# A change to a kernel

A Trainium2 kernel in Tile. Each change is traced through the code before it is run; then its result is given, and at the end why.

## The inputs

From the reference program:

~~~python
kernel_name = 'mk_seq_preln_d1_jaxref_r4_762ed8'
~~~

The reference program's inputs, by name, type and shape:

~~~text
L0_attn_x: float32 [8, 512, 256]
L0_attn_fWin: float32 [256, 1160]
L0_attn_fconvw: float32 [4, 1, 640]
L0_attn_fconvb: float32 [640]
L0_attn_fdtb: float32 [8]
L0_attn_fAlog: float32 [8]
L0_attn_fD: float32 [8]
L0_attn_fnormw: float32 [512]
L0_attn_fWout: float32 [512, 256]
L0_attn_bWin: float32 [256, 1160]
L0_attn_bconvw: float32 [4, 1, 640]
L0_attn_bconvb: float32 [640]
L0_attn_bdtb: float32 [8]
L0_attn_bAlog: float32 [8]
L0_attn_bD: float32 [8]
L0_attn_bnormw: float32 [512]
L0_attn_bWout: float32 [512, 256]
L0_attn_Wo: float32 [512, 256]
L0_attn_bo: float32 [256]
L0_ffn_W: float32 [256, 256]
L0_ffn_b: float32 [256]
L0_ffn_V_r: float32 [256, 32]
L0_ffn_C: float32 [256, 32]
~~~

## The kernel

This version passes the check below. Parts that the changes do not touch are left out, as marked.

~~~python
from contextlib import ExitStack
import concourse.bass as bass
import concourse.tile as tile
from concourse import mybir
from concourse.masks import make_identity
from concourse._compat import with_exitstack
F32 = mybir.dt.float32
AF = mybir.ActivationFunctionType
ALU = mybir.AluOpType
PSUM = bass.MemoryType.PSUM
DRAM = bass.MemoryType.DRAM
P = 128
NB, L, DM = 8, 512, 256
NC = L // P
DI = 512
NS = 64
NH, HD = 8, 64
NK = DM // P
NBLK = DI // P
DPROJ = 2 * DI + 2 * NS + NH
XBC0, DT0 = DI, 2 * DI + 2 * NS
NSG = 2
R = 32
EPS = 1e-5
# ... lines 25 to 42 left out
):
# ... lines 44 to 46 left out
    def pin():
        for i in traced[pinned["upto"]:]:
            if i.engine in pinned:
                tc.add_manual_dep(
                    i, pinned[i.engine].name,
                    mybir.DependencyInfo(mybir.DependencyClass.NoSync, mybir.DependencyReason.DATA),
                    reason="order",
                )
            pinned[i.engine] = i
        pinned["upto"] = len(traced)
    pe, dve, act, pool, sp = nc.tensor, nc.vector, nc.scalar, nc.gpsimd, nc.sync
    const = ctx.enter_context(tc.tile_pool(name="const", bufs=1))
    dram = ctx.enter_context(tc.tile_pool(name="dram", bufs=2, space=DRAM))
    p_seed = ctx.enter_context(tc.tile_pool(name="p_seed", bufs=1, space=PSUM))
    p_proj = ctx.enter_context(tc.tile_pool(name="p_proj", bufs=3, space=PSUM))
    p_tr = ctx.enter_context(tc.tile_pool(name="p_tr", bufs=2, space=PSUM))
    p_y = ctx.enter_context(tc.tile_pool(name="p_y", bufs=2, space=PSUM))
    xin = ctx.enter_context(tc.tile_pool(name="xin", bufs=2))
    seqp = ctx.enter_context(tc.tile_pool(name="seq", bufs=2))
    small = ctx.enter_context(tc.tile_pool(name="small", bufs=2))
    convp = ctx.enter_context(tc.tile_pool(name="conv", bufs=2))
    chp = ctx.enter_context(tc.tile_pool(name="chunk", bufs=2))
    outp = ctx.enter_context(tc.tile_pool(name="outp", bufs=2))
    def ps(p, shape, name):
        return p.tile(shape, F32, name=name, tag=p.name)
    xt = {}
    def load(b, chunks=1):
        xt[b] = xin.tile([P, NC, DM], F32, name=f"x_{b}", tag="x")
        for c in range(0, NC, NC // chunks):
            cs = slice(c, c + NC // chunks)
            sp.dma_start(out=xt[b][:, cs], in_=x[b].rearrange("(c p) d -> p c d", p=P)[:, cs])
    win_sb = const.tile([P, 2, NK, DT0], F32, name="win_sb")
    wdt = const.tile([P, NK, 2, 56], F32, name="wdt")
    conv_sb = const.tile([P, 2, NBLK + 1, 5], F32, name="conv_sb")
    normw_sb = const.tile([P, 2, NBLK], F32, name="normw_sb")
    bo_sb = const.tile([P, DM], F32, name="bo_sb")
    bf_sb = const.tile([P, DM], F32, name="bf_sb")
    dcol = const.tile([P, 2, NBLK], F32, name="dcol")
    dtb_col = const.tile([P, 1], F32, name="dtb_col")
    a_col = const.tile([P, 1], F32, name="a_col")
    def load_win(d, cols):
        sp.dma_start(out=win_sb[:, d, :, cols], in_=win[d].rearrange("(k p) n -> p k n", p=P)[:, :, cols])
    load(0, NC)
    for d in range(2):
        act.dma_start(out=conv_sb[:, d], in_=conv[d].rearrange("(k p) j -> p k j", p=P))
    load_win(0, slice(XBC0, DT0))
    load(1)
    load_win(1, slice(XBC0, DT0))
    pool.memset(wdt, 0.0)
    for d in range(2):
# ... lines 97 to 100 left out
        rows = slice(d * 64, (d + 1) * 64)
# ... lines 102 to 105 left out
    wd2 = const.tile([P, NK, 32], F32, name="wd2")
# ... lines 107 to 115 left out
        for two in range(2):
# ... lines 117 to 120 left out
    ident = const.tile([P, P], F32, name="ident")
    make_identity(nc, ident)
    seed = p_seed.tile([P, NC * P], F32, name="seed")
    zeros = const.tile([P, 1], F32, name="zeros")
    pool.memset(zeros, 0.0)
    neghalf = const.tile([P, NC], F32, name="neghalf")
    pool.memset(neghalf, -0.5)
    eps_col = const.tile([P, 1], F32, name="eps_col")
    pool.memset(eps_col, EPS / P)
    upto = const.tile([P, P + 1], F32, name="upto")
    pool.memset(upto, 1.0)
    onward = const.tile([P, P + 1], F32, name="onward")
    pool.memset(onward, 1.0)
    samed = const.tile([P, P], F32, name="samed")
# ... lines 135 to 137 left out
    fold = const.tile([P, 64], F32, name="fold")
    pool.tensor_tensor(fold, ident[:, :64], ident[:, 64:], ALU.add)
    wy = const.tile([P, 2, NBLK, DM], F32, name="wy")
    wf = const.tile([P, NK, DM], F32, name="wf")
    staged = {}
    def load_weights():
        for d in range(2):
            wot = chp.tile([P, NK, DI], F32, name=f"wot{d}", tag="lam", bufs=6)
            sp.dma_start(out=wot, in_=wout_t[d].rearrange("(k p) n -> p k n", p=P))
            wo_sb = chp.tile([P, NK, DM], F32, name=f"wo_sb{d}", tag="yg", bufs=12)
            sp.dma_start(out=wo_sb, in_=wo[d * DM:(d + 1) * DM].rearrange("(k p) n -> p k n", p=P))
            staged[d] = wot, wo_sb
        wt_sb = chp.tile([P, NK, DM], F32, name="wt_sb", tag="yg", bufs=12)
        sp.dma_start(out=wt_sb, in_=w_t.rearrange("(k p) n -> p k n", p=P))
        vt_sb = outp.tile([R, DM], F32, name="vt_sb", tag="xh2")
        sp.dma_start(out=vt_sb, in_=v_t)
        ct_sb = outp.tile([R, DM], F32, name="ct_sb", tag="xh2")
# ... lines 155 to 157 left out
        sp.dma_start(out=bf_sb, in_=b_ffn.to_broadcast([P, DM]))
    def prepare_wy(d, blks, aside=False):
        wot, wo_sb = staged[d]
        pw = ps(p_y, [P, 2, DM], f"pwy_{d}_{blks[0]}")
        for j, blk in enumerate(blks):
            for k in range(NK):
                pe.matmul(
                    pw[:, j, :], lhsT=wot[:, k, blk * P:(blk + 1) * P], rhs=wo_sb[:, k, :],
                    start=(k == 0), stop=(k == NK - 1),
                )
        for j, blk in enumerate(blks):
            to, scale = wy[:, d, blk, :], normw_sb[:, d, blk:blk + 1]
            if aside:
                act.activation(to, pw[:, j, :], AF.Copy, scale=scale)
            else:
                dve.tensor_scalar(to, pw[:, j, :], scale, None, ALU.mult)
    def prepare_wf():
        wt_sb, vt_sb, ct_sb = staged["ffn"]
        for k in range(NK):
            pw = ps(p_y, [P, DM], f"pwf_{k}")
            pe.matmul(pw, lhsT=vt_sb[:, k * P:(k + 1) * P], rhs=ct_sb, start=True, stop=True)
            dve.tensor_tensor(wf[:, k, :], pw, wt_sb[:, k, :], ALU.add)
    def statistics(src, n, name, only=None, mv=None):
        if mv is None:
            mv = small.tile([P, n, 2], F32, name=f"{name}_mv", tag=f"mv{n}")
        for c in range(n) if only is None else only:
            st = small.tile([P, 6], F32, name=f"{name}_st{c}", tag="st", bufs=4)
            dve.bn_stats(st, src[:, c, :])
            dve.bn_aggr(mv[:, c, :], st)
        return mv
    def inverse(mv, n, name):
        rs = small.tile([P, n], F32, name=f"{name}_rs", tag=f"lnrs{n}")
        pool.tensor_scalar(rs, mv[:, :, 1], 1.0, EPS, ALU.mult, ALU.add)
        pool.tensor_tensor(rs, rs, neghalf[:, :n], ALU.pow)
        return rs
    def scales(mv, n, name):
        rs = inverse(mv, n, name)
        nm = small.tile([P, n], F32, name=f"{name}_nm", tag=f"lnnm{n}")
        pool.tensor_tensor(nm, mv[:, :, 0], rs, ALU.mult)
        pool.tensor_scalar(nm, nm, -1.0, None, ALU.mult)
        return rs, nm
    seq = {b: {} for b in range(NB)}
    def stats1(b, c0):
        seq[b]["mv"] = statistics(xt[b], NC, f"ln1_{b}", range(c0, c0 + 2), seq[b].get("mv"))
    def scales1(b):
        seq[b]["rsnm"] = scales(seq[b].pop("mv"), NC, f"ln1_{b}")
    def norm1(b):
        rs, nm = seq[b].pop("rsnm")
        for c in range(NC):
            act.activation(
                xt[b][:, c, :], xt[b][:, c, :], AF.Identity, bias=nm[:, c:c + 1], scale=rs[:, c:c + 1]
            )
    def turn1(b, k):
        if k == 0:
            seq[b]["xhT"] = seqp.tile([P, NK, L], F32, name=f"xhT_{b}", tag="xhT", bufs=3)
        pt = ps(p_tr, [P, L], f"pxh_{b}_{k}")
        for c in range(NC):
            pe.transpose(pt[:, c * P:(c + 1) * P], xt[b][:, c, k * P:(k + 1) * P], ident)
        act.copy(seq[b]["xhT"][:, k, :], pt)
        if k == NK - 1:
            xt.pop(b)
    def sm(name, b0, shape=(P, P), bufs=1):
        return small.tile(list(shape), F32, name=f"{name}_{b0}", tag=name, bufs=bufs)
    F, W = slice(0, 64), slice(64, P)
    def softplus_v(b0, of):
        v, e = sm("v", b0) if b0 == 0 else of, sm("e", b0)
        act.activation(v, of, AF.Identity, bias=dtb_col[:, 0:1])
        act.activation(e, v, AF.Abs)
        act.activation(e, e, AF.Exp, scale=-1.0)
        return v, e
    def steps_raw(b0):
        half = L // 2
# ... lines 230 to 238 left out
        raw = convp.tile([P, half], F32, name=f"raw_{b0}", tag="raw", bufs=1)
        act.copy(raw, pd)
        rows = sm("v", b0)
        for d in range(2):
            for n, (i, j) in enumerate(quarters):
                for c in range(NC // 2):
                    r, o = d * 64 + ((j * (NC // 2) + c) * NSG + i) * NH, 32 * n + d * NH
                    sp.dma_start(out=rows[r:r + NH, :], in_=raw[o:o + NH, c * P:(c + 1) * P])
        return rows
    def steps_direct(pd, b0, i):
        for c in range(NC // 2):
            o = 24 - (c * NSG + i) * NH
            for k in range(NK):
                for n in range(4):
                    d, j = divmod(n, 2)
                    at = (j * (NC // 2) + c) * P
                    pe.matmul(
                        pd[32 * n:32 * (n + 1), :], lhsT=wdt[:, k, d, o:o + 32],
                        rhs=seq[b0 + i]["xhT"][:, k, at:at + P],
                        start=(i == 0 and c == 0 and k == 0), stop=(i == NSG - 1 and c == NC // 2 - 1 and k == NK - 1),
                        skip_group_check=True, tile_position=(0, 32 * n),
                    )
    class Steps:
        def __init__(self, b0, v, e):
            self.b0, self.v, self.e = b0, v, e
            self.r, self.dt = (sm(k, b0) for k in ("r", "dt"))
        def ratio(m):
            pzu = ps(p_proj if m.b0 else p_tr, [P, 2, P], f"pzu_{m.b0}")
            m.z, m.u = pzu[:, 0, :], pzu[:, 1, :]
            dve.tensor_scalar(m.z, m.e, 2.0, None, ALU.add)
            dve.reciprocal(m.r, m.z)
            dve.tensor_tensor(m.e, m.e, m.r, ALU.mult)
            dve.tensor_tensor(m.u, m.e, m.e, ALU.mult)
        def series(m):
            pol, u = m.r, m.u
            dve.tensor_scalar(pol, u, 1.0 / (2 * LOG1P_TERMS - 1), None, ALU.mult)
            for j in range(LOG1P_TERMS - 2, 0, -1):
                dve.scalar_tensor_tensor(pol, pol, 1.0 / (2 * j + 1), u, ALU.add, ALU.mult)
            dve.scalar_tensor_tensor(m.z, pol, 1.0, m.e, ALU.add, ALU.mult)
            dve.tensor_scalar(m.dt, m.v, 0.0, None, ALU.max)
            dve.scalar_tensor_tensor(m.dt, m.z, 2.0, m.dt, ALU.mult, ALU.add)
            dve.tensor_scalar(m.r, m.dt, a_col[:, 0:1], -1e30, ALU.mult, ALU.max)
        def exponential(m):
            m.da = m.v
            act.activation(m.da, m.r, AF.Exp)
        def decays(m):
            da = m.da
            dve.tensor_tensor_scan(upto[:, 1:], da, zeros.to_broadcast([P, P]), 1.0, ALU.mult, ALU.add)
            dve.tensor_tensor_scan(onward[:, P - 1::-1], da[:, ::-1], zeros.to_broadcast([P, P]), 1.0, ALU.mult, ALU.add)
            dve.memset(da[F, 0:1], 0.0)
            dve.memset(da[W, P - 1:P], 0.0)
            g = {}
            g["dat"] = dram.tile([P, P], F32, name=f"dat_{m.b0}", tag="dat")
            g["dec"] = dram.tile([P, P], F32, name=f"dec_{m.b0}", tag="dec")
# ... lines 293 to 297 left out
        def weigh(m):
            wl = m.e
            pool.tensor_tensor(wl[F], onward[F, 1:], m.dt[F], ALU.mult)
            pool.tensor_tensor(wl[W], upto[W, :P], m.dt[W], ALU.mult)
            seq[m.b0]["g"]["rows"] = m.dt, wl
    def steps_last(b0):
        g = seq[b0]["g"]
        last = g["last"] = sm("last", b0, (P, 64))
        act.activation(last[F], fold[F], AF.Copy, scale=upto[F, P:])
        act.activation(last[W], fold[W], AF.Copy, scale=onward[W, 0:1])
    def steps_by_token(b0):
        g = seq[b0]["g"]
        dt, wl = g.pop("rows")
        pt = ps(p_tr, [P, 2, P], f"pdw_{b0}")
        pe.transpose(pt[:, 0, :], dt, ident)
        pe.transpose(pt[:, 1, :], wl, ident)
        g["dw"] = sm("dw", b0, (P, 2, P), bufs=2)
        act.copy(g["dw"], pt)
    def steps_total(b0):
        g = seq[b0]["g"]
        pt = ps(p_tr, [P, NC, NSG * NH], f"ptot_{b0}")
        pe.matmul(pt.rearrange("p c j -> p (c j)"), lhsT=samed, rhs=g.pop("last"), start=True, stop=True)
        g["tot"] = sm("tot", b0, (P, NC, NSG * NH), bufs=2)
        act.copy(g["tot"][F], pt[F])
        act.copy(g["tot"][W], pt[W, ::-1, :])
    class Block:
        def __init__(self, b, d, blk):
            self.b, self.d, self.blk, self.s = b, d, blk, seq[b]
        def project(self, pool_of=None):
            b, d, blk, s = self.b, self.d, self.blk, self.s
            if ("xc", d) not in s and blk < NBLK:
                s["xc", d] = seqp.tile([P, NBLK, L], F32, name=f"xc_{b}_{d}", tag="xc", bufs=4)
            c0 = XBC0 + blk * P
            pp = self.pp = ps(pool_of or p_proj, [P, L], f"pp_{b}_{d}_{blk}")
            for k in range(NK):
                pe.matmul(
                    pp, lhsT=win_sb[:, d, k, c0:c0 + P], rhs=s["xhT"][:, k, :],
                    start=(k == 0), stop=(k == NK - 1),
                )
            if blk == NBLK:
                self.acc = convp.tile([P, L], F32, name=f"acc_{b}_{d}", tag="acc")
            else:
                self.acc = s["xc", d][:, blk, :]
            self.w = conv_sb[:, d, blk, :]
        def tap(self):
            act.activation(self.acc, self.pp, AF.Identity, bias=self.w[:, 4:5], scale=self.w[:, 3:4])
        def convolve(self):
            for j in range(1, 4):
                to, of = slice(j, L), slice(0, L - j)
                if self.d:
                    to, of = of, to
                dve.scalar_tensor_tensor(
                    self.acc[:, to], self.pp[:, of], self.w[:, 3 - j:4 - j], self.acc[:, to],
                    ALU.mult, ALU.add,
                )
        def convolve_aside(self):
            for j in range(1, 4):
                to, of = slice(j, L), slice(0, L - j)
                if self.d:
                    to, of = of, to
                tmp = chp.tile([P, L], F32, name=f"tmp_{self.b}_{self.d}_{self.blk}_{j}", tag="yg", bufs=12)
                act.activation(tmp[:, to], self.pp[:, of], AF.Copy, scale=self.w[:, 3 - j:4 - j])
                pool.tensor_tensor(self.acc[:, to], self.acc[:, to], tmp[:, to], ALU.add)
        def silu(self):
            b, d, s = self.b, self.d, self.s
            if self.blk < NBLK:
                act.activation(self.acc, self.acc, AF.Silu)
                return
            if "bb" not in s:
                s["bb"] = seqp.tile([P, NC, P], F32, name=f"bb_{b}", tag="bb")
                s["cc"] = seqp.tile([P, NC, P], F32, name=f"cc_{b}", tag="cc")
            bs, cs = slice(0, NS), slice(NS, P)
            for to, rows in ((s["bb"], bs), (s["cc"], cs)):
                half = to[d * NS:(d + 1) * NS]
                act.activation(
                    half if d == 0 else half[:, ::-1, :],
                    self.acc[rows, :].rearrange("p (c t) -> p c t", c=NC), AF.Silu,
                )
    def tokenwise_b(b, pool_of=None):
        s = seq[b]
        pt = ps(pool_of or p_tr, [P, NC, P], f"pbn_{b}")
        for c in range(NC - 1):
            pe.transpose(pt[:, c, :], s["bb"][:, c, :], ident)
        s["bn"] = seqp.tile([P, NC - 1, P], F32, name=f"bn_{b}", tag="bn")
        act.copy(s["bn"], pt[:, :NC - 1, :])
    def hb(ap):
        return ap.rearrange("p (h e) -> p h e", h=NH)
    class Gates:
        def __init__(self, b, c2):
            self.s, self.name, self.pz = seq[b], f"{b}_{c2}", {}
            self.c0 = (2 * c2, NC - 2 - 2 * c2)
            self.s["gates", c2] = self
            self.sz = chp.tile([P, 2, NBLK, 2, P], F32, name=f"sz_{self.name}", tag="sz")
        def of(self, d, second):
            return self.sz[:, d, :, second, :]
        def project(self, d, half):
            cols = slice(self.c0[d] * P, (self.c0[d] + 2) * P)
            pz = self.pz[d, half] = ps(p_proj, [P, 2, 2 * P], f"pz_{self.name}_{d}_{half}")
            for j in range(2):
                blk = 2 * half + j
                for k in range(NK):
                    pe.matmul(
                        pz[:, j, :], lhsT=win_sb[:, d, k, blk * P:(blk + 1) * P],
                        rhs=self.s["xhT"][:, k, cols], start=(k == 0), stop=(k == NK - 1),
                    )
        def silu(self, d, half):
            pz = self.pz.pop((d, half))
            to = self.sz[:, d, 2 * half:2 * half + 2]
            act.activation(
                to if d == 0 else to[:, :, ::-1, :], pz.rearrange("p b (c t) -> p b c t", c=2), AF.Silu
            )
        def project_one(self, d, second):
            n = self.c0[d] + (second if d == 0 else 1 - second)
            pz = self.pz[d, second] = ps(p_proj, [P, NBLK, P], f"pz_{self.name}_{d}_{second}")
            for blk in range(NBLK):
                for k in range(NK):
                    pe.matmul(
                        pz[:, blk, :], lhsT=win_sb[:, d, k, blk * P:(blk + 1) * P],
                        rhs=self.s["xhT"][:, k, n * P:(n + 1) * P], start=(k == 0), stop=(k == NK - 1),
                    )
        def silu_one(self, d, second):
            act.activation(self.of(d, second), self.pz.pop((d, second)), AF.Silu)
    class Pair:
        def __init__(self, b, c):
            self.b, self.c, self.s = b, c, seq[b]
            self.cn = (c, NC - 1 - c)
            self.tcol = [slice(n * P, (n + 1) * P) for n in self.cn]
            self.name = f"{b}_{c}"
            self.r0 = [d * 64 + (n * NSG + self.s["i"]) * NH for d, n in enumerate(self.cn)]
            self.xdt, self.xw = {}, {}
        def tile(self, tag, shape, bufs=2, d=""):
            return chp.tile(list(shape), F32, name=f"{tag}_{self.name}_{d}", tag=tag, bufs=bufs)
        def fetch(m):
            m.lam = [m.tile("lam", (P, NH, P), 6, d) for d in range(2)]
            for d in range(2):
                sp.dma_start(out=m.lam[d].rearrange("p h t -> p (h t)"), in_=m.spread("dat", d, P))
        def fetch_dec(m):
            if m.c:
                m.dec = m.tile("dec", (P, NH, P))
                for d in range(2):
                    sp.dma_start(
                        out=m.dec[d * NS:(d + 1) * NS].rearrange("p h t -> p (h t)"),
                        in_=m.spread("dec", d, NS),
                    )
        def spread(m, key, d, rows):
            of = m.s["g"][key][m.r0[d]:m.r0[d] + NH, :]
            return of.rearrange("h t -> (h t)").unsqueeze(0).to_broadcast([rows, NH * P])
        def scale_c(m):
            if m.c:
                pool.tensor_tensor(
                    m.dec, m.dec, m.s["cc"][:, m.c, :].unsqueeze(1).to_broadcast([P, NH, P]), ALU.mult
                )
        def scan(m, d):
            for a in range(2):
                lam = m.lam[d].rearrange("p (a h) t -> p a (h t)", a=2)[:, a, :]
                sd = seed
                if d:
                    lam, sd = lam[:, ::-1], seed[:, ::-1]
                dve.tensor_tensor_scan(lam, lam, sd, 0.0, ALU.mult, ALU.add)
        def silu_x(m, d):
            x = m.s["xc", d][:, :, m.tcol[d]]
            act.activation(x, x, AF.Silu)
        def turn(m, d, pool_of=None):
            pt = ps(pool_of or p_tr, [P, DI], f"pxs_{m.name}_{d}")
            for blk in range(NBLK):
                pe.transpose(pt[:, blk * P:(blk + 1) * P], m.s["xc", d][:, blk, m.tcol[d]], ident)
            m.xw[d] = m.tile("xs", (P, DI), 4, d)
            act.copy(m.xw[d], pt)
        def scale_x(m, d):
            dw = m.s["g"]["dw"]
            cols = slice(m.r0[d], m.r0[d] + NH)
            m.xdt[d] = m.tile("xdt", (P, DI), 4, d)
            for j, to in ((0, m.xdt[d]), (1, m.xw[d])):
                if j == 0 or m.c < NC - 1:
                    pool.tensor_tensor(
                        hb(to), hb(m.xw[d]), dw[:, j, cols].unsqueeze(2).to_broadcast([P, NH, HD]), ALU.mult
                    )
        def cb(m):
            m.pcb = [ps(p_tr, [P, P], f"cb_{m.name}_{d}") for d in range(2)]
            for d in range(2):
                for u in range(2):
                    rows, us = slice(d * NS, (d + 1) * NS), slice(u * 64, (u + 1) * 64)
                    pe.matmul(
                        m.pcb[d][us, :], lhsT=m.s["bb"][rows, m.c, us], rhs=m.s["cc"][rows, m.c, :],
                        start=True, stop=True,
                    )
        def mix(m, d):
            dve.tensor_tensor(
                m.lam[d], m.lam[d], m.pcb[d].unsqueeze(1).to_broadcast([P, NH, P]), ALU.mult
            )
        def skip(m, d):
            yg = m.s["yg", d, m.cn[d]] = m.tile("yg", (P, NBLK, P), 12, d)
            for blk in range(NBLK):
                act.activation(
                    yg[:, blk, :], m.s["xc", d][:, blk, m.tcol[d]], AF.Copy, scale=dcol[:, d, blk:blk + 1]
                )
        def decay_state(m):
            if 0 < m.c < NC - 1:
                tot = m.s["g"]["tot"][:, m.c, m.s["i"] * NH:(m.s["i"] + 1) * NH]
                m.h_new = m.tile("h", (P, DI))
                pool.tensor_tensor(
                    hb(m.h_new), hb(m.s["h"]), tot.unsqueeze(2).to_broadcast([P, NH, HD]), ALU.mult
                )
        def outputs(m):
            m.py = [ps(p_y, [P, NBLK, P], f"py_{m.name}_{d}") for d in range(2)]
            def add(d, h, lhsT, rhs, first, last):
                blk, two = divmod(h, 2)
                pe.matmul(
                    m.py[d][two * HD:(two + 1) * HD, blk, :], lhsT=lhsT, rhs=rhs, start=first, stop=last,
                    skip_group_check=True,
                )
            order = [(d, 2 * blk + two) for blk in range(NBLK) for d in range(2) for two in range(2)]
            if m.c:
                for d, h in order:
                    rows = slice(d * NS, (d + 1) * NS)
                    add(d, h, m.s["h"][rows, h * HD:(h + 1) * HD], m.dec[rows, h, :], h < 2, False)
            for d in range(2):
                for h in range(NH):
                    add(d, h, m.xdt[d][:, h * HD:(h + 1) * HD], m.lam[d][:, h, :], m.c == 0 and h < 2, h >= NH - 2)
        def add_state(m):
            if m.c == NC - 1:
                return
            pst = m.pst = ps(p_proj, [P, DI], f"pst_{m.name}")
            for d in range(2):
                rows = slice(d * NS, (d + 1) * NS)
                pe.matmul(pst[rows, :], lhsT=m.s["bn"][:, m.c, rows], rhs=m.xw[d], start=True, stop=True)
        def new_state(m):
            if m.c == NC - 1:
                return
            if m.c == 0:
                m.h_new = m.tile("h", (P, DI))
                act.copy(m.h_new, m.pst)
            else:
                dve.tensor_tensor(m.h_new, m.h_new, m.pst, ALU.add)
            m.s["h"] = m.h_new
        def evict(m, d):
            yg = m.s["yg", d, m.cn[d]]
            dve.tensor_tensor(yg, m.py[d], yg, ALU.add)
        def gates(m, d):
            return m.s["gates", m.c // 2].of(d, m.c % 2)
        def times_gate(m, d):
            yg = m.s["yg", d, m.cn[d]]
            pool.tensor_tensor(yg, yg, m.gates(d), ALU.mult)
        def square(m, d):
            act.activation(m.gates(d), m.s["yg", d, m.cn[d]], AF.Square)
        def norm_sum(m):
            m.ss = ps(p_tr, [P, 2, P], f"ss_{m.name}")
            for d in range(2):
                pe.transpose(m.ss[:, d, :], m.gates(d)[:, 0, :], ident)
        def norm_mean(m):
            m.rs = small.tile([P, 2], F32, name=f"rms_{m.name}", tag="rms", bufs=8)
            for d in range(2):
                act.activation(
                    m.ss[:, d, :], m.ss[:, d, :], AF.Identity, bias=eps_col[:, 0:1], scale=1.0 / DI,
                    accum_out=m.rs[:, d:d + 1],
                )
        def norm_power(m):
            pool.tensor_tensor(m.rs, m.rs, neghalf[:, :2], ALU.pow)
            for d in range(2):
                m.s["rs", d, m.cn[d]] = m.rs[:, d:d + 1]
        def presum(m):
            sq = m.s["gates", m.c // 2].sz[:, :, :, m.c % 2, :]
            pool.tensor_tensor(sq[:, :, :2], sq[:, :, :2], sq[:, :, 2:], ALU.add)
            pool.tensor_tensor(sq[:, :, 0], sq[:, :, 0], sq[:, :, 1], ALU.add)
    class Tail:
        def __init__(self, b, c):
            self.b, self.c, self.s, self.name = b, c, seq[b], f"{b}_{c}"
            self.last = (b, c) == (NB - 1, NC - 1)
            self.adds = dve if begin[ends.index((b, c))] in range(n - NC, n) else pool
            self.rows = slice(c * P, (c + 1) * P)
        def load(t):
            t.x1 = outp.tile([P, 1, DM], F32, name=f"x1_{t.name}", tag="x1", bufs=4)
            sp.dma_start(out=t.x1[:, 0, :], in_=x[t.b, t.rows, :])
        def bias1(t):
            t.adds.tensor_tensor(t.x1[:, 0, :], t.x1[:, 0, :], bo_sb, ALU.add)
        def project(t):
            if t.last:
                t.pm = [ps(p_proj, [P, DM], f"pm_{t.name}_{d}") for d in range(2)]
            else:
                at = begin[ends.index((t.b, t.c))]
                pm = ps(p_proj if at >= n - NC and (t.b, t.c) != (NB - 1, 2) else p_y, [P, 2, DM], f"pm_{t.name}")
                t.pm = [pm[:, d, :] for d in range(2)]
            for d in range(2):
                yg = t.s.pop(("yg", d, t.c))
                for blk in range(NBLK):
                    pe.matmul(
                        t.pm[d], lhsT=yg[:, blk, :], rhs=wy[:, d, blk, :],
                        start=(blk == 0), stop=(blk == NBLK - 1),
                    )
        def residual(t):
            for d in range(2):
                dve.scalar_tensor_tensor(
                    t.x1[:, 0, :], t.pm[d], t.s["rs", d, t.c], t.x1[:, 0, :], ALU.mult, ALU.add
                )
            t.mv = statistics(t.x1, 1, f"ln2_{t.name}")
        def scales(t):
            t.rs, t.nm = scales(t.mv, 1, f"ln2_{t.name}")
        def norm2(t):
            t.xh = outp.tile([P, DM], F32, name=f"xh2_{t.name}", tag="xh2")
            act.activation(t.xh, t.x1[:, 0, :], AF.Identity, bias=t.nm, scale=t.rs)
        def norm2_v(t):
            rs = inverse(t.mv, 1, f"ln2_{t.name}")
            t.xh = outp.tile([P, DM], F32, name=f"xh2_{t.name}", tag="xh2")
            dve.tensor_scalar(t.xh, t.x1[:, 0, :], t.mv[:, 0, 0:1], rs, ALU.subtract, ALU.mult)
        def bias2(t):
            t.adds.tensor_tensor(t.x1[:, 0, :], t.x1[:, 0, :], bf_sb, ALU.add)
        def turn(t):
            pt = ps(p_tr, [P, NK, P], f"pxt_{t.name}")
            for k in range(NK):
                pe.transpose(pt[:, k, :], t.xh[:, k * P:(k + 1) * P], ident)
            t.xT = outp.tile([P, NK, P], F32, name=f"xT_{t.name}", tag="xT")
            act.copy(t.xT, pt)
        def ffn(t):
            t.pf = ps(p_proj if t.b == NB - 1 and t.c in (0, 3) else p_y, [P, DM], f"pf_{t.name}")
            for k in range(NK):
                pe.matmul(t.pf, lhsT=t.xT[:, k, :], rhs=wf[:, k, :], start=(k == 0), stop=(k == NK - 1))
        def add_ffn(t):
            dve.tensor_tensor(t.x1[:, 0, :], t.pf, t.x1[:, 0, :], ALU.add)
        def store(t):
            sp.dma_start(out=out[t.b, t.rows, :], in_=t.x1[:, 0, :])
    blocks = [(d, blk) for blk in [NBLK, *range(NBLK)] for d in range(2)]
    first = {key: Block(0, *key) for key in blocks}
    load_weights()
    xh = xt[0]
    halves = []
    for c0 in range(0, NC, 2):
        mv = statistics(xh[:, c0:c0 + 2], 2, f"ln1_0_{c0}")
        halves.append((mv, inverse(mv, 2, f"ln1_0_{c0}")))
    for half, (mv, rs) in enumerate(halves):
        for j in range(2):
            c = 2 * half + j
            dve.tensor_scalar(xh[:, c, :], xh[:, c, :], mv[:, j, 0:1], rs[:, j:j + 1], ALU.subtract, ALU.mult)
    seq[0]["xhT"] = seqp.tile([P, NK, L], F32, name="xhT_0", tag="xhT", bufs=3)
    pt = [ps(p_tr, [P, L], f"pxh_0_{k}") for k in range(NK)]
    for c in range(NC):
        for k in range(NK):
            pe.transpose(pt[k][:, c * P:(c + 1) * P], xh[:, c, k * P:(k + 1) * P], ident)
    act.copy(seq[0]["xhT"][:, 0, :], pt[0])
    dve.tensor_copy(seq[0]["xhT"][:, 1, :], pt[1])
    xt.pop(0)
    load(2)
    def projected(*key):
        first[key].project(p_y if key[1] in (2, 3) else None)
    def tap(*key):
        first[key].tap()
    def conv(*key):
        first[key].convolve()
    for j in range(NC):
        act.copy(seed[:, j * P:(j + 1) * P], ident)
# ... lines 647 to 649 left out
    scales1(1)
    projected(0, NBLK)
    tap(0, NBLK)
    projected(0, 0)
    conv(0, NBLK)
    tap(0, 0)
    projected(0, 1)
    norm1(1)
    pdt = ps(p_y, [P, P], "pdt_0")
    steps_direct(pdt, 0, 0)
    tap(0, 1)
    projected(0, 2)
    for k in range(NK):
# ... lines 663 to 681 left out
    st.weigh()
    order = [(b, c) for b in range(NB) for c in range(NC)]
    n = len(order)
    pairs = {i: Pair(*order[i]) for i in range(2)}
    for i in range(2):
        pairs[i].fetch()
        pairs[i].fetch_dec()
    q = pairs[0]
    projected(1, 1)
    tap(1, 1)
    conv(1, NBLK)
    first[1, 1].convolve_aside()
    projected(1, 2)
    tap(1, 2)
    conv(1, 0)
    projected(1, 3)
    tap(1, 3)
    first[1, 3].convolve_aside()
    q.silu_x(0)
    first[0, NBLK].silu()
    gates = Gates(0, 0)
    gates.project_one(0, 0)
    gates.project_one(1, 0)
    steps_by_token(0)
    q.turn(0)
    conv(1, 2)
    q.scale_x(0)
    first[1, NBLK].silu()
    q.silu_x(1)
    ahead = Block(1, *blocks[0])
    ahead.project()
    prepare_wy(0, (0, 1), True)
    q.turn(1, p_y)
    q.cb()
    q.scan(0)
    q.scan(1)
    gates.silu_one(0, 0)
    q.scale_x(1)
    prepare_wy(0, (2, 3), True)
    tokenwise_b(0, p_y)
    pairs[1].silu_x(0)
    gates.silu_one(1, 0)
    pairs[1].silu_x(1)
    q.skip(0)
# ... lines 726 to 729 left out
    todo = {}
    for b in range(1, NB):
        if b == 1:
            share = ((0, 0, 4), (0, 1, 3), (0, 2, 3))
        else:
            share = ((b - 2, 3, 3), (b - 1, 0, 3), (b - 1, 1, 1), (b - 1, 2, 3))
        k = 0
# ... lines 737 to 743 left out
    def when(t, *what):
        for one in t if isinstance(t, list) else [t]:
            if one is not None:
                for w in what:
                    if w:
                        getattr(one, w)()
    def begun(at):
        return [tails[j] for j in range(n) if begin[j] == at]
    def gated(i):
        ones = []
        if i < NC - 1:
            b, c = order[i + 1]
            g = seq[b]["gates", c // 2] if c % 2 else Gates(b, c // 2)
            ones += [(g.project_one, g.silu_one, d, c % 2) for d in range(2)]
        d = i % 2
        b, c = order[min(i + 2 - d, n - 1)]
        if NC - 2 <= i < n - 2:
            g = seq[b]["gates", c // 2] if d else Gates(b, c // 2)
            ones += [(g.project, g.silu, d, half) for half in range(2)]
        return ones
    st = raw = late = before = None
    for i in range(n):
# ... lines 766 to 768 left out
        gates = None
        def gate(j):
            nonlocal gates
            if gates is None:
                gates = gated(i)
            if j < len(gates):
                gates[j][0](*gates[j][2:])
        def gate_silu(j):
            if j < len(gates):
                gates[j][1](*gates[j][2:])
        work = todo.get((b, c), [])
        work = work + [None] * (4 - len(work))
        even = b % NSG == 0
        ahead = b + 2 if even else b + 1
        if i + 2 < n:
            if not (st and not even and c == 2):
                pairs[i + 2] = Pair(*order[i + 2])
                pairs[i + 2].fetch()
        if (c == 0 if even else c == 1) and b + 3 < NB:
            load(b + 3)
        when(t0, "scales")
        hold = q is not None and c == NC - 1
        if work[0] is None or hold:
            when(t0, "norm2")
        if b:
            p.decay_state()
            if q:
                q.scale_c()
        p.outputs()
        early = q is not None and b == NB - 1
        if early:
            q.scan(0)
        for d in range(2):
            p.evict(d)
            p.times_gate(d)
        p.add_state()
        p.new_state()
        if q:
            q.turn(0)
            if not hold:
                q.turn(1)
        if hold:
            when(before, "norm_sum", "norm_mean")
            when(late, "silu")
        elif work[0] is not None:
            when(t0, "norm2")
        when(work[0], "project" if i else None, "tap")
        if hold:
            if work[0] is None:
                gate(0)
            q.turn(1)
        if not q:
            when(t[:1], "bias1", "project")
        when(t0, "turn")
        if not hold:
            when(before, "norm_sum", "norm_mean")
        for d in range(2):
            p.square(d)
        if even and c in (1, 3) and ahead < NB:
            norm1(ahead + (c == 3))
        if not hold:
            when(late, "silu")
        if st and not even and c == 2:
            st.exponential()
        if q:
            if not hold or work[0] is not None:
                gate(0)
            q.cb()
            gate_silu(0)
            if i == 0:
                steps_last(0)
            for d in range(2):
                q.scale_x(d)
        when(t0, "bias2")
        if q:
            if not early:
                q.scan(0)
            q.scan(1)
            q.skip(0)
        when(work[0], "convolve", "silu")
        if i == 0:
            prepare_wy(1, (0, 1))
        if q:
            q.mix(0)
            q.mix(1)
        if st and not even and c == 2:
            st.decays()
            steps_last(ahead)
            pairs[i + 2] = Pair(*order[i + 2])
            pairs[i + 2].fetch()
        when(t0, "ffn", "add_ffn")
        when(t if q else t[1:], "bias1")
        when(before, "norm_power")
        if q and not b:
            q.scale_c()
        p.presum()
        if st and not even and c == 2:
            st.weigh()
        for one in t:
            if q or one is not t[0]:
                when(one, "project")
            when(one, "residual")
        if even and 1 <= c <= 2 and ahead + 1 < NB:
            stats1(ahead + 1, 2 * c - 2)
        if even and c == 0 and ahead < NB:
            stats1(ahead, 2)
            if b == 0:
                stats1(ahead, 0)
            scales1(ahead)
        if not even and c == 3 and b + 3 < NB:
            stats1(b + 3, 0)
        if even and c == 2 and ahead + 1 < NB:
            scales1(ahead + 1)
        when(work[1], "project", "tap")
        if i == 0:
            prepare_wy(1, (2, 3))
        elif i == 1:
            prepare_wf()
        when(work[1], "convolve")
        if not even and c == 3 and ahead < NB:
            steps_total(ahead)
        if raw is not None and c == 1:
            st = Steps(b + 1, *softplus_v(b + 1, raw))
            raw = None
# ... lines 893 to 898 left out
        if i == 0:
            steps_total(0)
        if even and c in (1, 3) and ahead < NB:
            turn1(ahead + (c == 3), 0)
            turn1(ahead + (c == 3), 1)
        if b == 0:
            when(work[2:], "project", "tap")
# ... lines 906 to 923 left out
        late, before = work[2:] if i else work[1:], p
# ... lines 925 to 952 left out
def kernel(**inputs):
# ... lines 954 to 957 left out
    def both(name):
        return [g[f"L0_attn_f{name}"], g[f"L0_attn_b{name}"]]
# ... lines 960 to 977 left out
    args = [
        nc.dram_tensor(k, v.shape, mybir.dt.from_np(v.dtype), kind="ExternalInput").ap()
        for k, v in arrays.items()
    ]
    args.append(nc.dram_tensor("out_0_dram", (NB, L, DM), F32, kind="ExternalOutput").ap())
# ... lines 983 to 987 left out
~~~

## The check

Each version is built for the chip and then run in the instruction-level simulator with its race detector on. The run must end, and the outputs must be finite and agree with the reference within bounds. A version can fail by a data race, a semaphore race, a deadlock, NaN or inf, wrong values, a read of memory that it has not written, or a refusal by the build. The simulator fills memory that was never written with NaN and refuses most reads of bytes that still belong to an earlier tile. Tile gives a tile its slot at its first write; tiles of one tag take their slots in the order in which the code first writes them, while other ready work may be reordered; a deadlock over slots is found when the kernel is built.

## Change 1, to the kernel above

~~~diff
--- before.py
+++ after.py
@@ -58,7 +58,7 @@
     const = ctx.enter_context(tc.tile_pool(name="const", bufs=1))
     dram = ctx.enter_context(tc.tile_pool(name="dram", bufs=2, space=DRAM))
     p_seed = ctx.enter_context(tc.tile_pool(name="p_seed", bufs=1, space=PSUM))
-    p_proj = ctx.enter_context(tc.tile_pool(name="p_proj", bufs=3, space=PSUM))
+    p_work = [ctx.enter_context(tc.tile_pool(name=f"p_work{k}", bufs=1, space=PSUM)) for k in range(3)]
     p_tr = ctx.enter_context(tc.tile_pool(name="p_tr", bufs=2, space=PSUM))
     p_y = ctx.enter_context(tc.tile_pool(name="p_y", bufs=2, space=PSUM))
     xin = ctx.enter_context(tc.tile_pool(name="xin", bufs=2))
@@ -69,6 +69,12 @@
     outp = ctx.enter_context(tc.tile_pool(name="outp", bufs=2))
     def ps(p, shape, name):
         return p.tile(shape, F32, name=name, tag=p.name)
+    clock, free = [0.0], [0.0] * 3
+    def ps_work(shape, name, long, held):
+        k = min(range(3), key=lambda j: free[j])
+        clock[0] = max(clock[0], free[k]) + long
+        free[k] = clock[0] + held
+        return ps(p_work[k], shape, name)
     xt = {}
     def load(b, chunks=1):
         xt[b] = xin.tile([P, NC, DM], F32, name=f"x_{b}", tag="x")
@@ -263,7 +269,7 @@
             self.b0, self.v, self.e = b0, v, e
             self.r, self.dt = (sm(k, b0) for k in ("r", "dt"))
         def ratio(m):
-            pzu = ps(p_proj if m.b0 else p_tr, [P, 2, P], f"pzu_{m.b0}")
+            pzu = ps_work([P, 2, P], f"pzu_{m.b0}", 0.0, 7.0) if m.b0 else ps(p_tr, [P, 2, P], "pzu_0")
             m.z, m.u = pzu[:, 0, :], pzu[:, 1, :]
             dve.tensor_scalar(m.z, m.e, 2.0, None, ALU.add)
             dve.reciprocal(m.r, m.z)
@@ -323,12 +329,14 @@
     class Block:
         def __init__(self, b, d, blk):
             self.b, self.d, self.blk, self.s = b, d, blk, seq[b]
-        def project(self, pool_of=None):
+        def project(self, pool_of=None, held=4.0):
             b, d, blk, s = self.b, self.d, self.blk, self.s
             if ("xc", d) not in s and blk < NBLK:
                 s["xc", d] = seqp.tile([P, NBLK, L], F32, name=f"xc_{b}_{d}", tag="xc", bufs=4)
             c0 = XBC0 + blk * P
-            pp = self.pp = ps(pool_of or p_proj, [P, L], f"pp_{b}_{d}_{blk}")
+            pp = self.pp = ps(pool_of, [P, L], f"pp_{b}_{d}_{blk}") if pool_of else ps_work(
+                [P, L], f"pp_{b}_{d}_{blk}", 1.8, held
+            )
             for k in range(NK):
                 pe.matmul(
                     pp, lhsT=win_sb[:, d, k, c0:c0 + P], rhs=s["xhT"][:, k, :],
@@ -392,7 +400,7 @@
             return self.sz[:, d, :, second, :]
         def project(self, d, half):
             cols = slice(self.c0[d] * P, (self.c0[d] + 2) * P)
-            pz = self.pz[d, half] = ps(p_proj, [P, 2, 2 * P], f"pz_{self.name}_{d}_{half}")
+            pz = self.pz[d, half] = ps_work([P, 2, 2 * P], f"pz_{self.name}_{d}_{half}", 1.8, 1.3)
             for j in range(2):
                 blk = 2 * half + j
                 for k in range(NK):
@@ -406,9 +414,9 @@
             act.activation(
                 to if d == 0 else to[:, :, ::-1, :], pz.rearrange("p b (c t) -> p b c t", c=2), AF.Silu
             )
-        def project_one(self, d, second):
+        def project_one(self, d, second, held=1.3):
             n = self.c0[d] + (second if d == 0 else 1 - second)
-            pz = self.pz[d, second] = ps(p_proj, [P, NBLK, P], f"pz_{self.name}_{d}_{second}")
+            pz = self.pz[d, second] = ps_work([P, NBLK, P], f"pz_{self.name}_{d}_{second}", 1.8, held)
             for blk in range(NBLK):
                 for k in range(NK):
                     pe.matmul(
@@ -458,7 +466,7 @@
             x = m.s["xc", d][:, :, m.tcol[d]]
             act.activation(x, x, AF.Silu)
         def turn(m, d, pool_of=None):
-            pt = ps(pool_of or p_tr, [P, DI], f"pxs_{m.name}_{d}")
+            pt = ps(pool_of, [P, DI], f"pxs_{m.name}_{d}") if pool_of else ps_work([P, DI], f"pxs_{m.name}_{d}", 0.5, 0.8)
             for blk in range(NBLK):
                 pe.transpose(pt[:, blk * P:(blk + 1) * P], m.s["xc", d][:, blk, m.tcol[d]], ident)
             m.xw[d] = m.tile("xs", (P, DI), 4, d)
@@ -498,26 +506,30 @@
                 pool.tensor_tensor(
                     hb(m.h_new), hb(m.s["h"]), tot.unsqueeze(2).to_broadcast([P, NH, HD]), ALU.mult
                 )
-        def outputs(m):
+        def add(m, d, h, lhsT, rhs, first, last):
+            blk, two = divmod(h, 2)
+            pe.matmul(
+                m.py[d][two * HD:(two + 1) * HD, blk, :], lhsT=lhsT, rhs=rhs, start=first, stop=last,
+                skip_group_check=True,
+            )
+        def outputs_of_state(m):
             m.py = [ps(p_y, [P, NBLK, P], f"py_{m.name}_{d}") for d in range(2)]
-            def add(d, h, lhsT, rhs, first, last):
-                blk, two = divmod(h, 2)
-                pe.matmul(
-                    m.py[d][two * HD:(two + 1) * HD, blk, :], lhsT=lhsT, rhs=rhs, start=first, stop=last,
-                    skip_group_check=True,
-                )
-            order = [(d, 2 * blk + two) for blk in range(NBLK) for d in range(2) for two in range(2)]
             if m.c:
-                for d, h in order:
-                    rows = slice(d * NS, (d + 1) * NS)
-                    add(d, h, m.s["h"][rows, h * HD:(h + 1) * HD], m.dec[rows, h, :], h < 2, False)
-            for d in range(2):
-                for h in range(NH):
-                    add(d, h, m.xdt[d][:, h * HD:(h + 1) * HD], m.lam[d][:, h, :], m.c == 0 and h < 2, h >= NH - 2)
+                for blk in range(NBLK):
+                    for d in range(2):
+                        for h in (2 * blk, 2 * blk + 1):
+                            rows = slice(d * NS, (d + 1) * NS)
+                            m.add(d, h, m.s["h"][rows, h * HD:(h + 1) * HD], m.dec[rows, h, :], h < 2, False)
+        def outputs_within(m, d):
+            clock[0] += 1.5
+            for h in range(NH):
+                m.add(
+                    d, h, m.xdt[d][:, h * HD:(h + 1) * HD], m.lam[d][:, h, :], m.c == 0 and h < 2, h >= NH - 2
+                )
         def add_state(m):
             if m.c == NC - 1:
                 return
-            pst = m.pst = ps(p_proj, [P, DI], f"pst_{m.name}")
+            pst = m.pst = ps_work([P, DI], f"pst_{m.name}", 1.0, 1.2)
             for d in range(2):
                 rows = slice(d * NS, (d + 1) * NS)
                 pe.matmul(pst[rows, :], lhsT=m.s["bn"][:, m.c, rows], rhs=m.xw[d], start=True, stop=True)
@@ -541,7 +553,7 @@
         def square(m, d):
             act.activation(m.gates(d), m.s["yg", d, m.cn[d]], AF.Square)
         def norm_sum(m):
-            m.ss = ps(p_tr, [P, 2, P], f"ss_{m.name}")
+            m.ss = ps_work([P, 2, P], f"ss_{m.name}", 0.3, 1.3)
             for d in range(2):
                 pe.transpose(m.ss[:, d, :], m.gates(d)[:, 0, :], ident)
         def norm_mean(m):
@@ -572,10 +584,11 @@
             t.adds.tensor_tensor(t.x1[:, 0, :], t.x1[:, 0, :], bo_sb, ALU.add)
         def project(t):
             if t.last:
-                t.pm = [ps(p_proj, [P, DM], f"pm_{t.name}_{d}") for d in range(2)]
+                t.pm = [ps_work([P, DM], f"pm_{t.name}_{d}", 1.8, 2.0) for d in range(2)]
             else:
                 at = begin[ends.index((t.b, t.c))]
-                pm = ps(p_proj if at >= n - NC and (t.b, t.c) != (NB - 1, 2) else p_y, [P, 2, DM], f"pm_{t.name}")
+                mine = at >= n - NC and (t.b, t.c) != (NB - 1, 2)
+                pm = ps_work([P, 2, DM], f"pm_{t.name}", 3.5, 2.0) if mine else ps(p_y, [P, 2, DM], f"pm_{t.name}")
                 t.pm = [pm[:, d, :] for d in range(2)]
             for d in range(2):
                 yg = t.s.pop(("yg", d, t.c))
@@ -602,13 +615,14 @@
         def bias2(t):
             t.adds.tensor_tensor(t.x1[:, 0, :], t.x1[:, 0, :], bf_sb, ALU.add)
         def turn(t):
-            pt = ps(p_tr, [P, NK, P], f"pxt_{t.name}")
+            pt = ps_work([P, NK, P], f"pxt_{t.name}", 0.3, 1.0)
             for k in range(NK):
                 pe.transpose(pt[:, k, :], t.xh[:, k * P:(k + 1) * P], ident)
             t.xT = outp.tile([P, NK, P], F32, name=f"xT_{t.name}", tag="xT")
             act.copy(t.xT, pt)
         def ffn(t):
-            t.pf = ps(p_proj if t.b == NB - 1 and t.c in (0, 3) else p_y, [P, DM], f"pf_{t.name}")
+            mine = t.b == NB - 1 and t.c in (0, 3)
+            t.pf = ps_work([P, DM], f"pf_{t.name}", 1.0, 1.0) if mine else ps(p_y, [P, DM], f"pf_{t.name}")
             for k in range(NK):
                 pe.matmul(t.pf, lhsT=t.xT[:, k, :], rhs=wf[:, k, :], start=(k == 0), stop=(k == NK - 1))
         def add_ffn(t):
@@ -637,7 +651,7 @@
     xt.pop(0)
     load(2)
     def projected(*key):
-        first[key].project(p_y if key[1] in (2, 3) else None)
+        first[key].project(p_y if key[1] in (2, 3) else None, 20.0)
     def tap(*key):
         first[key].tap()
     def conv(*key):
@@ -700,16 +714,16 @@
     q.silu_x(0)
     first[0, NBLK].silu()
     gates = Gates(0, 0)
-    gates.project_one(0, 0)
-    gates.project_one(1, 0)
+    gates.project_one(0, 0, 20.0)
+    gates.project_one(1, 0, 20.0)
     steps_by_token(0)
-    q.turn(0)
+    q.turn(0, p_tr)
     conv(1, 2)
     q.scale_x(0)
     first[1, NBLK].silu()
     q.silu_x(1)
     ahead = Block(1, *blocks[0])
-    ahead.project()
+    ahead.project(held=20.0)
     prepare_wy(0, (0, 1), True)
     q.turn(1, p_y)
     q.cb()
@@ -794,15 +808,21 @@
             p.decay_state()
             if q:
                 q.scale_c()
-        p.outputs()
+        p.outputs_of_state()
+        if q and i:
+            q.cb()
+        p.add_state()
+        for d in range(2):
+            p.outputs_within(d)
+        if q and not i:
+            q.cb()
         early = q is not None and b == NB - 1
         if early:
             q.scan(0)
+        p.new_state()
         for d in range(2):
             p.evict(d)
             p.times_gate(d)
-        p.add_state()
-        p.new_state()
         if q:
             q.turn(0)
             if not hold:
@@ -812,7 +832,9 @@
             when(late, "silu")
         elif work[0] is not None:
             when(t0, "norm2")
-        when(work[0], "project" if i else None, "tap")
+        if work[0] and i:
+            work[0].project(held=6.0)
+        when(work[0], "tap")
         if hold:
             if work[0] is None:
                 gate(0)
@@ -833,7 +855,6 @@
         if q:
             if not hold or work[0] is not None:
                 gate(0)
-            q.cb()
             gate_silu(0)
             if i == 0:
                 steps_last(0)
@@ -879,7 +900,9 @@
             stats1(b + 3, 0)
         if even and c == 2 and ahead + 1 < NB:
             scales1(ahead + 1)
-        when(work[1], "project", "tap")
+        if work[1]:
+            work[1].project(held=3.0)
+        when(work[1], "tap")
         if i == 0:
             prepare_wy(1, (2, 3))
         elif i == 1:
~~~

### Trace

**Step 1. The diff, hunk by hunk.**
- Pools: `p_proj` (bufs=3) becomes `p_work[0..2]`, each bufs=1.
- `ps_work` picks the pool with the smallest modelled `free`, while the code is traced.
- `ratio`: for b0>0 `pzu` moves to `ps_work`.
- `Block.project`, `Gates.project`, `project_one`, `add_state`, `Tail.project` and some `ffn` tiles: `p_proj` to `ps_work`.
- `Pair.turn`, `norm_sum`, `Tail.turn`: `p_tr` to `ps_work`.
- `outputs` splits into `outputs_of_state` and `outputs_within`.
- Prologue: held=20.0 estimates, and `q.turn(0, p_tr)`.
- Loop: `q.cb` and `add_state` move earlier; `new_state` now precedes the evictions.
- `work[0]` and `work[1]` call `project` with explicit `held`.

**Step 2. Banks and names.** Before: 1+3+2+2 = 8 banks. After: 1+1+1+1+2+2 = 8. Each tile is at most 512 fp32, one 2 KiB bank. `tag=p.name` gives the three pools separate tags. Every printed `p_proj` use is replaced; the choice of pool for `pd` in `steps_raw` is left out and is not guessed. `held=20.0` matches `project(self, pool_of=None, held=4.0)`. `clock` and `free` are lists changed in place, so no `nonlocal` is needed.

**Step 3. Does a wrong time estimate corrupt data?** The floats only choose a pool. A reused bank is still a Tile slot, taken at first write after the earlier tile's release. The remaining danger is a cycle: a PE write waits for a reader that is queued behind something needing a later PE instruction. `pin()` keeps each engine in traced order, so each early pick must be tested.

**Step 4. Prologue picks.** (0,NBLK): pool 0, free 21.8. (0,0): pool 1, 23.6. (0,1): pool 2, 25.4. Blocks with blk 2 or 3 use `p_y`. Lines 663 to 681 are left out; the two missing blocks there that use `ps_work`, (1,NBLK) and (1,0), would take pools 0 and 1 (43.6, 45.4). (1,1) takes pool 2, 47.2. The gates take pool 0 (65.4), after `conv(1, NBLK)`, and pool 1 (67.2), after `conv(1, 0)`. `ahead` takes pool 2 (69.0), after `first[1, 1].convolve_aside()`. Clock is 49.0. In the printed part, each previous reader is traced before the reuse.

**Step 5. Trip i=0.** `add_state` takes pool 0: clock 66.4, free 67.6. Two `outputs_within` bring the clock to 69.4. `q.turn(0)` takes pool 1 (free 70.7). `q.turn(1)` takes pool 0 (71.2), whose `pst` was already copied by `new_state`. `gate(0)` then sees [71.2, 70.7, 69.0] and takes pool 2, where `ahead` still lives if it is `work[0]`, as the `"project" if i else None` text of the old line indicates. Its `convolve` is traced later. Is this a cycle?

DVE ahead of that convolve has the evictions, fed by earlier PE work, and `q.scan(0)`, `q.scan(1)`, fed by DMA. The convolve needs `acc`, tapped on ACT before `gate(0)`. Nothing there needs the new `project_one`, so PE merely stalls.

**Step 6. `work[0]` in general.** Between its project and `when(work[0], "convolve", "silu")` PE may request a bank for `q.turn(1)`, `t.turn`, `norm_sum` or `gate(0)`. DVE before the convolve again holds evictions and scans, plus `new_state` at c=1 and c=2, whose PE work is traced earlier. Hitting the block's bank is a stall, not a loop. `work[1]` is projected, tapped and convolved with only `p_y` users printed between.

**Step 7. Hold trips.** A gate bank held over `q.turn(1)` would be dangerous: its copy precedes `gate_silu(0)` on ACT. That order needs `work[0] is None` with c=3; the printed shares leave only (6,3), i=27. With C the clock: `q.turn(0)` frees at C+1.3, `norm_sum` at C+2.1, and the gate on the third pool at C+4.1. `q.turn(1)` then picks the C+1.3 pool, whose copy is traced. `t.turn` picks the C+2.1 pool, read already by `norm_mean`. If the gate instead takes the first pool, the next picks are the other two, so its own bank is avoided.

**Step 8. The move of `cb`.** `cb` holds both `p_tr` banks until `mix`. Between them, `Pair.turn`, `norm_sum` and `Tail.turn` used `p_tr`; all three have left it. `turn1` and the printed `steps_total` calls come after `mix`. Are `bb` and `cc` written before the earlier read? `blocks` begins with the NBLK pair, and shares start at (b-2,3), or at (0,0) for b=1, while the first `cb` for b runs in (b-1,3). For b=0 both `silu` calls stand in the prologue. The `when(late, "silu")` now after `cb` therefore concerns other blocks at that point.

**Step 9. Accumulation and state.** `outputs_of_state` starts only h=0 and h=1, which cover different partition halves. `outputs_within` has first=False for c>0. `add_state` and `cb` write other banks in between. The Trainium skill's PSUM page says `first_mm` clears the bank over the quadrants written, so the open `py` groups keep their bits. `m.s["h"]` is replaced only in `new_state`, after its PE reads are traced. At c=3 both state methods return.

**Step 10. Last trip.** At i=31, t[0] may project before `t0.turn`, while its residual is traced after `add_ffn`. If `turn` took that `pm` bank, PE would wait on DVE, which would wait on the later ffn. With `pm` in `ps_work` its free time is D+2.0, D being the clock after it. The turn takes an older pool (D+1.3) and `norm_sum` the other (D+1.9), both different from `pm`. This closes narrowly.

**Step 11. Epilogue.** Lines 925 to 952 are left out. The last tail takes two banks, free at E+3.8 and E+5.6; another tail's turn can take the third with free E+4.9. A following ffn would pick the first `pm` bank. It loops if that `add_ffn` precedes the last residual on DVE. That order is not printed, so this stays a possibility rather than a finding.

**Step 12. Forecast.** No race follows from the picks, since slots still carry dependencies. The riskiest printed reuse is the gate over `ahead` at i=0, closed by the DVE order up to `when(work[0], "convolve", "silu")`. The remaining risk is a slot deadlock in the unprinted ending. A pass is the more likely result.

Verdict before the run: it passes the check (chance of passing: 73 in 100).

### Result

The version passed the check.

## Why change 1 passed

A near version deadlocked:

~~~text
DeadlockException: Deadlock detected!
Tile pp_1_0_4_470 (needed by I-471, InstMatmult from kernel.py::341) is waiting for a slot of tag 'p_work0' of pool 'p_work0' (bufs=1); all of that tag's slots are held by pz_0_0_0_0_431.
Tile lam_0_2_0_530 (needed by I-532, InstDMACopy from kernel.py::441) is waiting for a slot of tag 'lam' of pool 'chunk' (bufs=6); all of that tag's slots are held by lam_0_0_0_378, lam_0_0_1_379, lam_0_1_0_382, lam_0_1_1_383, wot0_159, wot1_163.
If the tiles on a line above must be live at the same time, raise bufs= for their tag or give some of them another tag.
  line 1006, in kernel: with tile.TileContext(nc) as tc:
~~~

From that version to this one:

~~~diff
--- before.py
+++ after.py
@@ -415,7 +415,7 @@
                 to if d == 0 else to[:, :, ::-1, :], pz.rearrange("p b (c t) -> p b c t", c=2), AF.Silu
             )
-        def project_one(self, d, second):
+        def project_one(self, d, second, held=1.3):
             n = self.c0[d] + (second if d == 0 else 1 - second)
-            pz = self.pz[d, second] = ps_work([P, NBLK, P], f"pz_{self.name}_{d}_{second}", 1.8, 1.3)
+            pz = self.pz[d, second] = ps_work([P, NBLK, P], f"pz_{self.name}_{d}_{second}", 1.8, held)
             for blk in range(NBLK):
                 for k in range(NK):
@@ -715,6 +715,6 @@
     first[0, NBLK].silu()
     gates = Gates(0, 0)
-    gates.project_one(0, 0)
-    gates.project_one(1, 0)
+    gates.project_one(0, 0, 20.0)
+    gates.project_one(1, 0, 20.0)
     steps_by_token(0)
     q.turn(0, p_tr)
@@ -724,5 +724,5 @@
     q.silu_x(1)
     ahead = Block(1, *blocks[0])
-    ahead.project()
+    ahead.project(held=20.0)
     prepare_wy(0, (0, 1), True)
     q.turn(1, p_y)
~~~

`ps_work` fixes a bank from estimated times while the code is traced, so a wrong estimate can close a cycle. The easiest place is `ahead.project`, traced before `gates.silu_one(0, 0)`.

With `held` 1.3, and two blocks in the omitted lines as the trace assumed, the free times at `ahead` are 46.7, 48.5 and 47.2. The pick is `p_work0`, which holds `pz_0_0_0_0`. The message names that pair: `pp_1_0_4_470` waits for a slot held by `pz_0_0_0_0_431`.

That slot needs `silu_one(0, 0)` on ACT. Ahead of it on ACT stand the activations of `prepare_wy(0, (0, 1), True)`, which need PE matmuls traced after `ahead.project`. `pin()` is written to keep each engine's order, so PE and ACT wait on each other. The `lam_0_2_0_530` line is likely a consequence: `wot0` is still needed by `prepare_wy(0, (2, 3), True)`, behind the blocked PE.

`gates.project_one(0, 0, 20.0)` and its twin make the times 65.4, 67.2 and 47.2, so `ahead` takes `p_work2`. Its previous owner's reader, `first[1, 1].convolve_aside()`, is already traced. `ahead.project(held=20.0)` then records that `ahead` stays live into the loop. The kernel before the change had one pool with `bufs=3`, where `ahead` could take any freed slot.

The rule on slots comes from the message, the order from the code.

On a chip. No chip run of this version is shown, and a pass in the simulator leaves that open.

The trace in hindsight. Step 4 decided it: 65.4, 67.2 and 47.2 recount correctly, and `ahead` lands on pool 2 at 69.0, over a bank whose reader is already traced. 

The trace did not name the ACT and PE cycle that a smaller estimate would have closed. Step 12 ranked the gate over `ahead` at i=0 as riskiest, and the near version broke at the reverse pair in the prologue.

Step 4 assumed two blocks in the omitted lines; the message's `p_work0` agrees with that. Step 5 inferred that `ahead` is `work[0]`. Step 11 rested on the omitted ending; the pass settles that Tile found no slot deadlock there.

To carry over. When a rotating PSUM pool is split into single-buffer pools chosen by estimated times, replay each pick and check that the previous owner's last reader does not stand, on its engine, behind work that needs PE instructions traced after the new write.
